# A change to a kernel

A Trainium2 kernel in raw Bass. Each change is traced through the code before it is run; then its result is given, and at the end why.

## The inputs

From the reference program:

~~~python
kernel_name = 'mk_xattn_ffn_d1_seqx_r2_2a8f8b'
~~~

The reference program's inputs, by name, type and shape:

~~~text
x: float32 [32, 256, 512]
ctx_1024: float32 [32, 256, 512]
mask_SxS2_bk0: bool [256, 256]
L0_xattn_wq: float32 [512, 512]
L0_xattn_bq: float32 [512]
L0_xattn_wk: float32 [512, 512]
L0_xattn_bk: float32 [512]
L0_xattn_wv: float32 [512, 512]
L0_xattn_bv: float32 [512]
L0_xattn_wo: float32 [512, 512]
L0_xattn_bo: float32 [512]
L0_ffn_w_gate: float32 [512, 8]
L0_ffn_c_fc: float32 [8, 512, 1536]
L0_ffn_c_proj: float32 [8, 768, 512]
~~~

## The kernel

This version passes the check below. Parts that the changes do not touch are left out, as marked.

~~~python
import concourse.bass as bass
from concourse import mybir
F32 = mybir.dt.float32
F32R = mybir.dt.float32r
BF16 = mybir.dt.bfloat16
I32 = mybir.dt.int32
U32 = mybir.dt.uint32
U8 = mybir.dt.uint8
ALU = mybir.AluOpType
ACT = mybir.ActivationFunctionType
X_AXIS = mybir.AxisListType.X
P = 128
BATCH, SEQ, D = 32, 256, 512
HEADS, DK = 16, 32
TILES = SEQ // P
DC = D // P
HPC = P // DK
TOKENS = BATCH * SEQ
EXPERTS, TOP_K, CAPACITY = 8, 2, 2048
DFF = 3 * D
GATE = DFF // 2
MC = GATE // P
SLOTS = CAPACITY // P
CHUNK = 512
CT = CHUNK // P
GROUPS = P // DK
QUARTERED = 16 * GROUPS * GROUPS
CHUNKS = CAPACITY // CHUNK
AHEAD = 2
PIECE = 2
PIECES = MC // PIECE
LN_EPS = 1e-5
MASKED = 1e9
OVER = float(1 << 20)
SCALE = float(DK) ** -0.5
RING = 8
PASSES = ((0, 0), (0, 1), (1, 0))
HALVES = 2
W_ORDER = (1, 0, 2, 3)
def need(eng, sem, value):
    if isinstance(value, int) and value <= 0:
        return
    eng.wait_ge(sem, value)
def is_step(n, number):
    return isinstance(n, int) and n == number
def settle(eng):
    eng.nop(nofuse=True)
def attention_block(nc, x, ctx_t, mask, w_attn, b_qk, b_v, b_o, w_gate, out, xn2_rows, table):
# ... lines 49 to 52 left out
    with ExitStack() as stack:
        def sb(name, shape, dt=F32):
            return stack.enter_context(nc.sbuf_tensor(name, shape, dt))
        def ps(name, shape):
            return stack.enter_context(nc.psum_tensor(name, shape, F32))
        def sem(name):
            return stack.enter_context(nc.semaphore(name))
# ... lines 60 to 70 left out
        ident = sb("ident", [P, P])
        before = sb("before", [P, P], BF16)
# ... lines 73 to 80 left out
        xt = [sb("xt_hi", [P, DC, SEQ], F32R), sb("xt_lo", [P, DC, SEQ], F32R)]
# ... lines 82 to 91 left out
        low = sb("low", [P, RING, TILES])
# ... lines 93 to 142 left out
        xt_hi_done = sem("xt_hi_done")
        xt_split = sem("xt_split")
# ... lines 145 to 191 left out
        STEPS = range(-2, BATCH + 3)
        def has(n):
            return 0 <= n < BATCH
        def load_c(eng, b):
            need(eng, ct_split, b * DC)
            settle(eng)
            eng.dma_start(cin[:, :, :], ctx_t[b]).then_inc(c_loaded, 16)
        def load_x(eng, b):
            need(eng, xn_ready, b - 1)
            need(eng, xbo_ready, (b - 1) * TILES)
            settle(eng)
            eng.dma_start(xin[:, b % 2, :, :], x_rows[b]).then_inc(x_loaded[b % 2], 16)
        with nc.Block() as block:
            @block.sync
            def _(sp):
                def load_w(i):
                    sp.dma_start(w_raw[i], w_attn[W_ORDER[i]]).then_inc(w_loaded[i], 16)
                def move(g):
                    need(sp, attended, g - 1)
                    if g == 0:
                        sp.wait_ge(w_split, 4)
                    for a in range(GROUPS):
                        settle(sp)
                        sp.wait_ge(turned, g // 2 * GROUPS + a + 1)
                        for j in range(GROUPS):
                            sp.dma_start(probs_m[a * DK:(a + 1) * DK, j, :],
                                         blocks[j * DK:(j + 1) * DK, a, :]).then_inc(moved, 16)
                load_x(sp, 0)
                load_c(sp, 0)
                load_w(0)
                sp.wait_ge(wg_cleared, 1)
                sp.dma_start(wg[:, :, 0:EXPERTS], w_gate).then_inc(setup_loaded, 16)
                sp.dma_start(bias_qk[:, :, :], b_qk).then_inc(setup_loaded, 16)
                sp.dma_start(bias_v[:, :], b_v).then_inc(setup_loaded, 16)
                sp.dma_start(bias_o[:, :], b_o).then_inc(setup_loaded, 16)
                sp.dma_start(mask_u8[:, :, :], mask.rearrange("(t p) k -> p t k", p=P)).then_inc(setup_loaded, 16)
                for i in range(1, 4):
                    load_w(i)
                sp.wait_ge(pool_const, 8)
                for e in range(EXPERTS):
                    sp.dma_start(table[e * CAPACITY:(e + 1) * CAPACITY, :].rearrange(
                        "(p s) r -> p s r", p=P), default_rec[:, :, :]).then_inc(defaults_stored, 16)
                sp.dma_start(out[TOKENS:TOKENS + P, :], zeros).then_inc(defaults_stored, 16)
                sp.dma_start(xn2_rows[TOKENS:TOKENS + P, :], zeros).then_inc(defaults_stored, 16)
                for g in range(0, BATCH * DC, 2):
                    move(g)
                sp.wait_ge(defaults_stored, 16 * (EXPERTS + 2))
                sp.wait_ge(x2_stored, 16 * BATCH)
                sp.wait_ge(xn2_stored, 16 * BATCH)
            @block.gpsimd
            def _(pool):
                nc.gpsimd.memset(wg[:, :, :], 0.0).then_inc(wg_cleared, 1)
                nc.gpsimd.memset(ident[:, :], 0.0).then_inc(pool_const, 1)
                nc.gpsimd.memset(before[:, :], 0.0).then_inc(pool_const, 1)
                nc.gpsimd.memset(zeros, 0.0).then_inc(pool_const, 1)
                nc.gpsimd.iota(default_rec[:, :, 0], pattern=[[0, SLOTS]], base=TOKENS,
                               channel_multiplier=1).then_inc(pool_const, 1)
                nc.gpsimd.iota(default_rec[:, :, 1], pattern=[[0, SLOTS]], base=0,
                               channel_multiplier=0).then_inc(pool_const, 1)
                nc.gpsimd.memset(half_pow[:, :], -0.5).then_inc(pool_const, 1)
                pool.wait_ge(pool_const, 6)
                nc.gpsimd.affine_select(out=ident[:, :], in_=ident[:, :], compare_op=ALU.not_equal, fill=1.0,
                                        base=0, pattern=[[-1, P]], channel_multiplier=1).then_inc(pool_const, 1)
                nc.gpsimd.affine_select(out=before[:, :], in_=before[:, :], compare_op=ALU.is_ge, fill=1.0,
                                        base=0, pattern=[[-1, P]], channel_multiplier=1).then_inc(pool_const, 1)
                nc.gpsimd.iota(expert_ids[:, :], pattern=[[1, EXPERTS]], base=0, channel_multiplier=0,
                               allow_small_or_imprecise_dtypes=True).then_inc(pool_const, 1)
                nc.gpsimd.iota(list_base[:, :, :], pattern=[[0, TILES], [CAPACITY, EXPERTS]], base=0,
                               channel_multiplier=0, allow_small_or_imprecise_dtypes=True).then_inc(pool_const, 1)
                nc.gpsimd.iota(tok_ids[:, :], pattern=[[P, TILES]], base=0, channel_multiplier=1,
                               allow_small_or_imprecise_dtypes=True).then_inc(pool_const, 1)
                nc.gpsimd.memset(sum_parts[:, :], 0.0).then_inc(sum_parts_ready, 1)
                for c in range(DC):
                    pool.wait_ge(sum_parts_ready, c + 1)
                    nc.gpsimd.affine_select(out=sum_parts[:, :], in_=sum_parts[:, :], compare_op=ALU.not_equal,
                                            fill=1.0, base=-c * DK, pattern=[[-1, EXPERTS]],
                                            channel_multiplier=1).then_inc(sum_parts_ready, 1)
                def records(b, i):
                    t, k = divmod(i, TOP_K)
                    pool.wait_ge(rec_ready, b + 1)
                    settle(pool)
                    nc.gpsimd.indirect_dma_start(
                        out=table[:, :],
                        out_offset=bass.IndirectOffsetOnAxis(ap=place_i[:, t, k:k + 1].bitcast(U32), axis=0),
                        in_=rec[:, t, k, :], in_offset=None, bounds_check=EXPERTS * CAPACITY - 1,
                        oob_is_err=False).then_inc(rec_stored, 16)
                def root(which, b, var_done, chain, rstd_done, used):
                    pool.wait_ge(var_done, b + 1)
                    need(pool, used, b)
                    settle(pool)
                    nc.gpsimd.tensor_scalar(shifted[:, which, :], moments[:, which, :, 1], LN_EPS, 0.0,
                                            ALU.add, ALU.add).then_inc(chain, 1)
                    pool.wait_ge(chain, b + 1)
                    nc.gpsimd.tensor_tensor(rstd[:, which, :], shifted[:, which, :], half_pow[:, :],
                                            ALU.pow).then_inc(rstd_done, 1)
                def split_c(b, c):
                    if c == 0:
                        pool.wait_ge(c_loaded, b * 16 + 16)
                        need(pool, v_full, TILES * (b - 1))
                        settle(pool)
                    nc.gpsimd.tensor_scalar(ct[0][:, b % 2, c, :], cin[:, c, :], 1.0, 1.0, ALU.mult,
                                            ALU.mult).then_inc(ct_hi_done, 1)
                    pool.wait_ge(ct_hi_done, b * DC + c + 1)
                    nc.gpsimd.tensor_tensor(ct[1][:, b % 2, c, :], cin[:, c, :],
                                            ct[0][:, b % 2, c, :].bitcast(F32),
                                            ALU.subtract).then_inc(ct_split, 1)
                def add_bias(b):
                    pool.wait_ge(x_loaded[b % 2], 16 * (b // 2 + 1))
                    if b == 0:
                        pool.wait_ge(setup_loaded, 80)
                        pool.wait_ge(defaults_stored, 16 * (EXPERTS + 2))
                    need(pool, x2_ready, b * TILES)
                    settle(pool)
                    for t in range(TILES):
                        nc.gpsimd.tensor_tensor(x_bo[:, t, :], xin[:, b % 2, t, :], bias_o[:, :],
                                                ALU.add).then_inc(xbo_ready, 1)
                def scale(g):
                    r = g % RING
                    pool.wait_ge(inverted, g + 1)
                    settle(pool)
                    for t in range(TILES):
                        last = nc.gpsimd.tensor_scalar(probs[:, r, t, :], probs[:, r, t, :],
                                                       row_inv[:, r, t:t + 1], 1.0, ALU.mult, ALU.mult)
                    last.then_inc(normed, 1)
# ... lines 316 to 343 left out
            def _(act):
                def weights_hi(i):
                    m = W_ORDER[i]
                    act.wait_ge(w_loaded[i], 16)
                    nc.scalar.activation(w_hi[:, m, :, :], w_raw[i], ACT.Copy,
                                         scale=1.0 if m else -SCALE).then_inc(w_hi_done, 1)
                def x_hi(b, t):
                    if t == 0:
                        need(act, q_full, b * 2)
                    act.wait_ge(xt_full, b * TILES + t + 1)
                    nc.scalar.copy(xt[0][:, :, t * P:(t + 1) * P], bank_a[:, :].rearrange(
                        "p (c i) -> p c i", c=DC)).then_inc(xt_hi_done, 1)
                def x2t_out(b, t):
                    if t == 0:
                        act.wait_ge(x2_stored, b * 16 + 16)
                    act.wait_ge(x2t_full, b * TILES + t + 1)
                    nc.scalar.copy(x2t[:, :, t * P:(t + 1) * P], bank_a[:, :].rearrange(
                        "p (c i) -> p c i", c=DC)).then_inc(x2t_ready, 1)
                def qk_out(which, b, half, bank):
                    act.wait_ge((q_full, k_full)[which], b * 2 + half + 1)
                    need(act, scored, (b - 1) * DC)
                    if b == 0:
                        act.wait_ge(dve_const, 4)
                        act.wait_ge(setup_loaded, 80)
                    for i in range(2):
                        m = half * 2 + i
                        nc.scalar.activation(qk[:, b % 2, which, m, :], bank[:, i * SEQ:(i + 1) * SEQ], ACT.Identity,
                                             bias=bias_qk[:, which, m:m + 1]).then_inc((q_ready, k_ready)[which], 1)
                def v_out(b, t):
                    act.wait_ge(v_full, b * TILES + t + 1)
                    if t == 0:
                        need(act, attended, (b - 1) * DC)
                    nc.scalar.copy(v[:, b % 2, t, :], (bank_b, bank_c)[t][:, :]).then_inc(v_ready, 1)
                def turned_out(g, r):
                    act.wait_ge(pe_turned, g // 2 * HPC + r + 1)
                    if r == 0:
                        need(act, attended, g - 1)
                    nc.scalar.copy(probs_t[:, r, :, :], scores_ps[r][:, :, :]).then_inc(pe_copied, 1)
                def attn_hi(g):
                    c = g % DC
                    act.wait_ge(attended, g // 2 * 2 + 2)
                    if c == 0:
                        need(act, wo_full, g // DC * TILES)
                    nc.scalar.activation(at[0][:, c, :], attn_ps[:, c % 2 * SEQ:(c % 2 + 1) * SEQ], ACT.Identity,
                                         bias=bias_v[:, c:c + 1]).then_inc(at_hi_done, 1)
                def exponents(g):
                    r = g % RING
                    act.wait_ge(masked, g + 1)
                    for t in range(TILES):
                        last = nc.scalar.activation(probs[:, r, t, :], probs[:, r, t, :],
                                                    ACT.Exp, scale=-1.0, bias=low[:, r, t:t + 1],
                                                    accum_out=row_sum[:, r, t:t + 1])
                    last.then_inc(exped, 1)
                def step(n):
# ... lines 398 to 433 left out
                    if late:
                        act.wait_ge(gate_full, n - 1)
                        need(act, logits_full, n - 2)
                        nc.scalar.copy(gate_parts[:, :], bank_a[:, 0:SEQ]).then_inc(gate_copied, 1)
                    if tail:
                        attn_hi(g - 2)
# ... lines 440 to 484 left out
            def _(dve):
                nc.vector.memset(ones[:, :], 1.0).then_inc(dve_const, 1)
                nc.vector.memset(members_before[:, :], 0.0).then_inc(dve_const, 1)
                ROUTE = 16
                def moments_of(which, b, source, chain, var_done):
                    for t in range(TILES):
                        nc.vector.bn_stats(stats[:, which, t, :], source[:, t, :]).then_inc(chain, 1)
                    dve.wait_ge(chain, (b + 1) * TILES)
                    settle(dve)
                    for t in range(TILES):
                        last = nc.vector.bn_aggr(moments[:, which, t, :], stats[:, which, t, :])
                    last.then_inc(var_done, 1)
                def normalise(which, source, dst, done):
                    for t in range(TILES):
                        last = nc.vector.tensor_scalar(dst[:, t, :], source[:, t, :], moments[:, which, t, 0:1],
                                                       rstd[:, which, t:t + 1], ALU.subtract, ALU.mult)
                    last.then_inc(done, 1)
                def normalise_x(b):
                    dve.wait_ge(ln1_rstd, b + 1)
                    need(dve, xt_full, b * TILES)
                    normalise(0, xin[:, b % 2], xn, xn_ready)
                def normalise_x2(b):
                    dve.wait_ge(ln2_rstd, b + 1)
                    need(dve, xn2_stored, b * 16)
                    need(dve, x2t_full, b * TILES)
                    normalise(1, x2, xn2, xn2_ready)
                def moments_x(b):
                    dve.wait_ge(x_loaded[b % 2], 16 * (b // 2 + 1))
                    settle(dve)
                    need(dve, xn_ready, b)
                    moments_of(0, b, xin[:, b % 2], ln1_step, ln1_var)
                def split_w(i):
                    m = W_ORDER[i]
                    dve.wait_ge(w_hi_done, i + 1)
                    nc.vector.scalar_tensor_tensor(w_lo[:, m, :, :], w_raw[i], 1.0 if m else -SCALE,
                                                   w_hi[:, m, :, :].bitcast(F32), ALU.mult,
                                                   ALU.subtract).then_inc(w_split, 1)
                def attn_lo(g):
                    c = g % DC
                    dve.wait_ge(at_hi_done, g // 2 * 2 + 2)
                    nc.vector.scalar_tensor_tensor(
                        at[1][:, c, :], attn_ps[:, c % 2 * SEQ:(c % 2 + 1) * SEQ], bias_v[:, c:c + 1],
                        at[0][:, c, :].bitcast(F32), ALU.add, ALU.subtract).then_inc(at_split, 1)
                def x_lo(b, t):
                    dve.wait_ge(xt_hi_done, b * TILES + t + 1)
                    nc.vector.tensor_tensor(xt[1][:, :, t * P:(t + 1) * P],
                                            bank_a[:, :].rearrange("p (c i) -> p c i", c=DC),
                                            xt[0][:, :, t * P:(t + 1) * P].bitcast(F32),
                                            ALU.subtract).then_inc(xt_split, 1)
                def mask_scores(g):
                    r = g % RING
# ... lines 536 to 548 left out
                def invert(g):
                    r = g % RING
                    dve.wait_ge(exped, g + 1)
                    nc.vector.reciprocal(row_inv[:, r, :], row_sum[:, r, :]).then_inc(inverted, 1)
                def turn(g, a):
                    dve.wait_ge(normed, (g + 1) * HPC)
                    if a == 0:
                        need(dve, moved, QUARTERED * (g // 2))
                    of = probs[:, g % 2 * HPC:g % 2 * HPC + HPC, :, :].rearrange("p h t k -> p (h t k)").rearrange(
                        "p (b a l) -> p b a l", a=GROUPS, l=DK)
                    nc.vector.transpose(blocks[:, a, :].rearrange("p (b l) -> p b l", l=DK),
                                        of[:, :, a, :]).then_inc(turned, 1)
                def x2_out(b, t):
                    dve.wait_ge(wo_full, b * TILES + t + 1)
                    if t == 0:
                        dve.wait_ge(xbo_ready, (b + 1) * TILES)
                        need(dve, logits_full, b)
                    nc.vector.tensor_tensor(x2[:, t, :], (bank_b, bank_c)[t][:, :], x_bo[:, t, :],
                                            ALU.add).then_inc(x2_ready, 1)
                def moments_x2(b):
                    dve.wait_ge(x2_ready, (b + 1) * TILES)
                    settle(dve)
                    need(dve, xn2_ready, b)
                    moments_of(1, b, x2, ln2_step, ln2_var)
                def logits_out(b):
                    dve.wait_ge(logits_full, b + 1)
                    need(dve, route_step, b * ROUTE)
                    nc.vector.tensor_copy(logits[:, :, :], bank_a[:, 0:TILES * EXPERTS].rearrange(
                        "p (t e) -> p t e", e=EXPERTS)).then_inc(logits_copied, 1)
                def route(b):
# ... lines 579 to 582 left out
                    for t in range(TILES):
                        nc.vector.max(top[:, t, :], logits[:, t, :]).then_inc(route_step, 1)
                    dve.wait_ge(route_step, base + 2)
                    settle(dve)
                    for t in range(TILES):
                        nc.vector.max_index(top_at[:, t, :], top[:, t, :],
                                            logits[:, t, :]).then_inc(route_step, 1)
                    nc.vector.tensor_tensor(fall[:, :, :], top[:, :, :],
                                            top[:, :, 0:1].to_broadcast([P, TILES, 8]),
                                            ALU.subtract).then_inc(fall_ready, 1)
                    dve.wait_ge(route_step, base + 4)
                    nc.vector.tensor_copy(top_id[:, :, :], top_at[:, :, 0:TOP_K]).then_inc(route_step, 1)
                    dve.wait_ge(route_step, base + 5)
                    for k in range(TOP_K):
                        nc.vector.tensor_tensor(
# ... lines 598 to 600 left out
                            ALU.is_equal).then_inc(route_step, 1)
                    dve.wait_ge(route_step, base + 7)
                    nc.vector.tensor_tensor(member[:, :, :], chosen[:, :, 0, :], chosen[:, :, 1, :],
                                            ALU.add).then_inc(member_ready, 1)
                def place_out(b):
                    dve.wait_ge(place_full, b + 1)
                    need(dve, rec_ready, b)
                    places = bank_a[:, 0:TILES * EXPERTS].rearrange("p (t e) -> p t e", e=EXPERTS)
                    nc.vector.tensor_scalar(over[:, :, :], places, float(CAPACITY), OVER, ALU.is_ge,
                                            ALU.mult).then_inc(route_step, 1)
                    nc.vector.tensor_tensor(place[:, :, :], places, list_base[:, :, :],
                                            ALU.add).then_inc(place_used, 1)
                def record(b):
# ... lines 614 to 618 left out
                    nc.vector.tensor_tensor(place[:, :, :], place[:, :, :], over[:, :, :],
                                            ALU.add).then_inc(route_step, 1)
                    dve.wait_ge(route_step, base + 1)
                    nc.vector.reciprocal(weight_inv[:, :], weight_sum[:, :]).then_inc(route_step, 1)
                    dve.wait_ge(route_step, base + 2)
                    for k in range(TOP_K):
                        last = nc.vector.tensor_tensor(place_k[:, :, k, :], chosen[:, :, k, :], place[:, :, :],
                                                       ALU.mult)
                    last.then_inc(place_step, 1)
                    dve.wait_ge(route_step, base + 3)
                    need(dve, rec_stored, b * 16 * TILES * TOP_K)
                    nc.vector.tensor_tensor(rec[:, :, :, 1].bitcast(F32), weight_exp[:, :, 0:TOP_K],
# ... lines 631 to 637 left out
                    dve.wait_ge(place_step, b * 2 + 2)
                    dve.wait_ge(route_step, base + 5)
                    nc.vector.tensor_copy(place_i[:, :, :], place_f[:, :, :]).then_inc(rec_ready, 1)
                    nc.vector.tensor_scalar(tok_ids[:, :], tok_ids[:, :], float(SEQ), None,
                                            ALU.add).then_inc(route_step, 1)
                    for t in range(TILES):
                        if t:
                            dve.wait_ge(route_step, base + 7)
                        nc.vector.tensor_tensor(members_before[:, :], members_before[:, :], member[:, t, :],
                                                ALU.add).then_inc(route_step, 1)
# ... lines 648 to 666 left out
                    def scores(g):
                        for r in range(HPC):
                            mask_scores(g * HPC + r)
                            if r >= 2:
                                invert(g * HPC + r - 2)
# ... lines 672 to 736 left out
            def _(pe):
                pe.wait_ge(pool_const, 11)
                def transposed(source, t, done):
                    for c in range(DC):
                        last = nc.tensor.transpose(bank_a[:, c * P:(c + 1) * P], source[:, t, c * P:(c + 1) * P],
                                                   ident[:, :])
                    last.then_inc(done, 1)
                def x_turn(b, t):
                    pe.wait_ge(xn_ready, b + 1)
                    if t:
                        pe.wait_ge(xt_split, b * TILES + 1)
                    else:
                        need(pe, logits_copied, b - 2)
                        need(pe, xt_split, b * TILES)
                    transposed(xn, t, xt_full)
                def x2_turn(b, t):
                    pe.wait_ge(xn2_ready, b + 1)
                    if t:
                        pe.wait_ge(x2t_ready, b * TILES + 1)
                    else:
                        need(pe, place_used, b)
                        if b == 0:
                            pe.wait_ge(xt_split, 3 * TILES)
                    transposed(xn2, t, x2t_full)
                def probs_turn(g, r):
                    if r == 0:
                        pe.wait_ge(normed, (g + 1) * HPC)
                    if g + 1 < BATCH * DC:
                        pe.wait_ge(masked, (g + 1) * HPC + r + 1)
                    for u in range(TILES):
                        for t in range(TILES):
                            last = nc.tensor.transpose(scores_ps[r][:, u, t * P:(t + 1) * P],
                                                       probs[:, (g * HPC + r) % RING, t, u * P:(u + 1) * P],
                                                       ident[:, :])
                    last.then_inc(pe_turned, 1)
                def columns(bank, i, m, matrix, rhs):
                    first = True
                    for c in range(DC):
                        for a, b in PASSES:
                            last = nc.tensor.matmul(bank[:, i * SEQ:(i + 1) * SEQ],
                                                    w_parts[a][:, matrix, c, m * P:(m + 1) * P], rhs[b][:, c, :],
                                                    start=first, stop=(c == DC - 1 and (a, b) == PASSES[-1]))
                            first = False
                    return last
                def rows(bank, matrix, lhs, t, done, half, split=None, base=0):
                    chunks = range(half * DC // HALVES, (half + 1) * DC // HALVES)
                    first = half == 0
                    for c in chunks:
                        if split is not None:
                            pe.wait_ge(split, base + c + 1)
                        for a, b in PASSES:
                            last = nc.tensor.matmul(bank[:, :], lhs[a][:, c, t * P:(t + 1) * P],
# ... lines 789 to 793 left out
                def attend(g):
# ... lines 795 to 798 left out
                    else:
                        pe.wait_ge(moved, QUARTERED * (g // 2 + 1))
                        need(pe, at_split, g)
                        of = probs_m[:, :, :].rearrange("p j (h t u l) -> p h u t j l", h=HPC, t=TILES, u=TILES)
# ... lines 803 to 823 left out
                def keys(b, m):
                    bank = (bank_b, bank_c)[m // 2]
                    if m == 0:
                        if b == 0:
                            pe.wait_ge(w_split, 1)
                        pe.wait_ge(ct_split, (b + 1) * DC)
                        need(pe, v_ready, (b - 1) * TILES + 1)
                    if m == 2:
                        need(pe, v_ready, b * TILES)
                    last = columns(bank, m % 2, m, 1, [part[:, b % 2, :, :] for part in ct])
                    if m % 2:
                        last.then_inc(k_full, 1)
                def queries(b, m):
                    bank = (bank_b, bank_c)[m // 2]
                    if m == 0:
                        if b == 0:
                            pe.wait_ge(w_split, 2)
                        pe.wait_ge(xt_split, (b + 1) * TILES)
                    if m % 2 == 0:
                        if b >= 2:
# ... lines 844 to 849 left out
                def values(b, t, half):
                    if half == 0:
                        if b == 0:
                            pe.wait_ge(w_split, 3)
                        if t == 0:
                            pe.wait_ge(ct_split, (b + 1) * DC)
                        pe.wait_ge(q_ready, b * DC + 2 * t + 2)
                    rows((bank_b, bank_c)[t], 2, [part[:, b % 2] for part in ct], t, v_full, half)
                def outputs(b, t, half):
                    if half == 0:
                        if b == 0 and t == 0:
                            pe.wait_ge(w_split, 4)
                        if has(b + 2):
                            pe.wait_ge(k_ready, (b + 2) * DC + 2 * t + 2)
                        elif has(b + 1):
                            pe.wait_ge(v_ready, (b + 1) * TILES + t + 1)
                        else:
                            pe.wait_ge(x2_ready, (b - 1) * TILES + t + 1)
                    rows((bank_b, bank_c)[t], 3, at, t, wo_full, half, at_split, b * DC)
                def gate(b):
                    if b == 0:
                        pe.wait_ge(setup_loaded, 80)
                        pe.wait_ge(dve_const, 6)
                    pe.wait_ge(x2t_ready, (b + 1) * TILES)
                    for c in range(DC):
                        last = nc.tensor.matmul(bank_a[c * DK:(c + 1) * DK, 0:SEQ], wg[:, c, :],
                                                x2t[:, c, :], start=True, stop=True)
                    last.then_inc(gate_full, 1)
                def gate_sum(b):
                    if b == 0:
                        pe.wait_ge(sum_parts_ready, DC + 1)
                    pe.wait_ge(gate_copied, b + 1)
                    for t in range(TILES):
                        last = nc.tensor.matmul(bank_a[:, t * EXPERTS:(t + 1) * EXPERTS],
                                                gate_parts[:, t * P:(t + 1) * P], sum_parts[:, :],
                                                start=True, stop=True)
                    last.then_inc(logits_full, 1)
                def places(b):
                    pe.wait_ge(member_ready, b + 1)
                    if has(b + 3):
                        pe.wait_ge(xt_split, (b + 4) * TILES)
                    need(pe, route_step, b * 16)
                    for t in range(TILES):
# ... lines 893 to 965 left out
def expert_block(nc, c_fc, c_proj, out, xn2_rows, table):
    from contextlib import ExitStack
    with ExitStack() as stack:
        def sb(name, shape, dt=F32):
            return stack.enter_context(nc.sbuf_tensor(name, shape, dt))
        def ps(name, shape):
            return stack.enter_context(nc.psum_tensor(name, shape, F32))
        def sem(name):
            return stack.enter_context(nc.semaphore(name))
        fc_raw = sb("fc_raw", [P, DC * 2, GATE])
        fc = [sb("fc_hi", [P, DC * 2, GATE], F32R), sb("fc_lo", [P, DC * 2, GATE], F32R)]
        pj_raw = sb("pj_raw", [P, MC, D])
        pj = [sb("pj_hi", [P, MC, D], F32R), sb("pj_lo", [P, MC, D], F32R)]
        lists = sb("lists", [P, EXPERTS, SLOTS, 2], I32)
        gather_ids = sb("gather_ids", [P, SLOTS, 2], I32)
        recs = sb("recs", [P, SLOTS, 2], I32)
        xg = sb("xg", [P, 2, CT, D])
        x_quarters = sb("x_quarters", [P, CT, GROUPS, P])
        x_turned = sb("x_turned", [P, CHUNK])
        xt = [sb("xe_hi", [P, 2, DC, CHUNK], F32R), sb("xe_lo", [P, 2, DC, CHUNK], F32R)]
        act_part = sb("act_part", [P, 2, CHUNK])
        hidden = sb("hidden", [P, 2, CHUNK])
        ht = [sb("ht_hi", [P, MC, CHUNK], F32R), sb("ht_lo", [P, MC, CHUNK], F32R)]
        y = sb("y", [P, CT, D])
        def x_turn(later, c):
            return (x_turned[:, :], hidden[:, 0, :], hidden[:, 1, :], act_part[:, 0, :])[0 if later else c]
        a_ps = [ps(f"a_ps{i}", [P, CHUNK]) for i in range(2)]
        g_ps = [ps(f"g_ps{i}", [P, CHUNK]) for i in range(2)]
        y_ps = [ps(f"y_ps{i}", [P, D]) for i in range(2)]
        lists_loaded = sem("lists_loaded")
        fc_loaded = [sem(f"fc_loaded{j}") for j in range(PIECES)]
        pj_loaded = sem("pj_loaded")
        fc_hi_done = sem("fc_hi_done")
        fc_split = sem("fc_split")
        pj_hi_done = sem("pj_hi_done")
        pj_split = sem("pj_split")
        ids_ready = sem("ids_ready")
        recs_ready = sem("recs_ready")
        gathered = [sem(f"gathered{i}") for i in range(2)]
        quartered = sem("quartered")
        x_turned_done = sem("x_turned_done")
        xt_hi_done = sem("xe_hi_done")
        xt_split = sem("xe_split")
        up_done = sem("up_done")
        silu_done = sem("silu_done")
        gated = sem("gated")
        ht_hi_done = sem("ht_hi_done")
        ht_split = sem("ht_split")
        down_done = sem("down_done")
        y_ready = sem("y_ready")
        added = sem("added")
        def experts(eng, expert):
            expert(0, False)
            with eng.Fori(1, EXPERTS - 1) as e:
                expert(e, False)
            expert(EXPERTS - 1, True)
        with nc.Block() as block:
            @block.sync
            def _(sp):
                sp.dma_start(lists[:, :, :, :], table.rearrange("(e p s) r -> p e s r", p=P, s=SLOTS)).then_inc(
                    lists_loaded, 16)
                def load_fc(e, j):
                    cols = slice(j * PIECE * P, (j + 1) * PIECE * P)
                    sp.dma_start(fc_raw[:, :, cols], c_fc[e].rearrange(
                        "p c (h i) -> p (c h) i", h=2)[:, :, cols]).then_inc(fc_loaded[j], 16)
                def quarter(q):
                    e, i = divmod(q, CHUNKS)
                    sp.wait_ge(gathered[i % 2], e * (8 * CT * CHUNKS) + 16 * CT * (i // 2 + 1))
                    need(sp, x_turned_done, q * DC)
                    settle(sp)
                    for j in range(GROUPS):
                        for a in range(GROUPS):
                            sp.dma_start(x_quarters[a * DK:(a + 1) * DK, :, j, :],
                                         xg[j * DK:(j + 1) * DK, i % 2, :, a * P:(a + 1) * P]).then_inc(quartered, 16)
                load_fc(0, 0)
                quarter(0)
                for j in range(1, PIECES):
                    load_fc(0, j)
                sp.dma_start(pj_raw[:, :, :], c_proj[0]).then_inc(pj_loaded, 16)
                for q in range(EXPERTS * CHUNKS - 1):
                    quarter(q + 1)
                    e, i = divmod(q, CHUNKS)
                    if e + 1 < EXPERTS:
                        if i < PIECES:
                            sp.wait_ge(fc_split, (e + 1) * MC)
                        else:
                            sp.wait_ge(pj_split, (e + 1) * MC)
                        sp.wait_ge(up_done, q * MC + MC // 2)
                        settle(sp)
                        if i < PIECES:
                            load_fc(e + 1, i)
                        else:
                            sp.dma_start(pj_raw[:, :, :], c_proj[e + 1]).then_inc(pj_loaded, 16)
            @block.gpsimd
            def _(pool):
                pool.wait_ge(lists_loaded, 16)
                def gather(q, e, i):
                    par = i % 2
                    rows = slice(i * CT, (i + 1) * CT)
                    if is_step(e, 0):
                        pass
                    elif i // 2:
                        pool.wait_ge(gathered[par], e * (8 * CT * CHUNKS))
                    else:
                        pool.wait_ge(gathered[par], e * (8 * CT * CHUNKS) - 16 * CT)
                    nc.gpsimd.tensor_copy(gather_ids[:, rows, :], lists[:, e, rows, :]).then_inc(ids_ready, 1)
                    pool.wait_ge(ids_ready, q + 1)
                    need(pool, quartered, (q - 1) * QUARTERED)
                    settle(pool)
                    for t in range(CT):
                        nc.gpsimd.indirect_dma_start(
                            out=xg[:, par, t, :], out_offset=None, in_=xn2_rows[:, :],
                            in_offset=bass.IndirectOffsetOnAxis(
                                ap=gather_ids[:, i * CT + t, 0:1].bitcast(U32), axis=0)).then_inc(gathered[par], 16)
                gather(0, 0, 0)
                gather(1, 0, 1)
                def expert(e, final):
                    for i in range(CHUNKS):
                        q = e * CHUNKS + i
                        if i < CHUNKS - AHEAD:
                            gather(q + AHEAD, e, i + AHEAD)
                        elif not final:
                            gather(q + AHEAD, e + 1, i + AHEAD - CHUNKS)
                        if i == 0:
                            need(pool, added, e * (16 * SLOTS))
                            settle(pool)
                            nc.gpsimd.tensor_copy(recs[:, :, :], lists[:, e, :, :]).then_inc(recs_ready, 1)
                            pool.wait_ge(recs_ready, e + 1)
                            settle(pool)
                        for t in range(CT):
                            need(pool, y_ready, q * CT + t + 1)
                            settle(pool)
                            need(pool, added, q * (16 * CT) + 16 * t)
                            settle(pool)
                            nc.gpsimd.indirect_dma_start(
                                out=out[:, :],
                                out_offset=bass.IndirectOffsetOnAxis(
                                    ap=recs[:, i * CT + t, 0:1].bitcast(U32), axis=0),
                                in_=y[:, t, :], in_offset=None, compute_op=ALU.add).then_inc(added, 16)
                experts(pool, expert)
                need(pool, added, 16 * EXPERTS * SLOTS)
            @block.scalar
            def _(act):
                def fc_hi(e, m):
                    act.wait_ge(fc_loaded[m // PIECE], e * 16 + 16)
                    need(act, up_done, e * (CHUNKS * MC) + (m + 1 - MC))
                    cols = slice(m * P, (m + 1) * P)
                    nc.scalar.copy(fc[0][:, :, cols], fc_raw[:, :, cols]).then_inc(fc_hi_done, 1)
                def pj_hi(e, k):
                    act.wait_ge(pj_loaded, e * 16 + 16)
                    need(act, down_done, e * SLOTS)
                    nc.scalar.copy(pj[0][:, k, :], pj_raw[:, k, :]).then_inc(pj_hi_done, 1)
                def turn(q, par, c):
                    need(act, up_done, (q - 1) * MC)
                    act.wait_ge(x_turned_done, q * DC + c + 1)
                    nc.scalar.copy(xt[0][:, par, c, :], x_turn(0 if is_step(q, 0) else 1, c)).then_inc(xt_hi_done, 1)
                fc_hi(0, 0)
                for c in range(DC):
                    turn(0, 0, c)
                for m in range(1, MC):
                    fc_hi(0, m)
                def expert(e, final):
                    for i in range(CHUNKS):
                        q = e * CHUNKS + i
                        for m in range(MC):
                            if i == 0:
                                pj_hi(e, m)
                            if m >= MC - DC and (i < CHUNKS - 1 or not final):
                                turn(q + 1, (i + 1) % 2, m - (MC - DC))
                            need(act, up_done, q * MC + m + 1)
                            need(act, gated, q * MC + m - 1)
                            nc.scalar.activation(act_part[:, m % 2, :], a_ps[m % 2][:, :],
                                                 ACT.Silu).then_inc(silu_done, 1)
                            need(act, gated, q * MC + m + 1)
                            need(act, down_done, q * CT)
                            nc.scalar.copy(ht[0][:, m, :], hidden[:, m % 2, :]).then_inc(ht_hi_done, 1)
                        for t in range(CT):
                            if i == CHUNKS - 1 and not final and t < MC // 2:
                                fc_hi(e + 1, 2 * t)
                                fc_hi(e + 1, 2 * t + 1)
                            need(act, down_done, q * CT + t + 1)
                            need(act, added, q * (16 * CT))
                            act.wait_ge(recs_ready, e + 1)
                            nc.scalar.activation(y[:, t, :], y_ps[t % 2][:, :], ACT.Copy,
                                                 scale=recs[:, i * CT + t, 1:2].bitcast(F32)).then_inc(y_ready, 1)
                experts(act, expert)
            @block.vector
            def _(dve):
                def low(dst, source, hi, done):
                    nc.vector.tensor_tensor(dst, source, hi.bitcast(F32), ALU.subtract).then_inc(done, 1)
                def fc_lo(e, m):
                    dve.wait_ge(fc_hi_done, e * MC + m + 1)
                    cols = slice(m * P, (m + 1) * P)
                    low(fc[1][:, :, cols], fc_raw[:, :, cols], fc[0][:, :, cols], fc_split)
                def turn(q, par, c):
                    if c == 0:
                        dve.wait_ge(quartered, q * QUARTERED + QUARTERED)
                    if not is_step(q, 0):
                        dve.wait_ge(xt_split, q * DC + c)
                    nc.vector.transpose(x_turn(0 if is_step(q, 0) else 1, c).rearrange("p (g l) -> p g l", l=DK),
                                        x_quarters[:, :, :, c * DK:(c + 1) * DK].rearrange(
                                            "p t j l -> p (t j) l")).then_inc(x_turned_done, 1)
                def turn_lo(q, par, c):
                    dve.wait_ge(xt_hi_done, q * DC + c + 1)
                    low(xt[1][:, par, c, :], x_turn(0 if is_step(q, 0) else 1, c), xt[0][:, par, c, :], xt_split)
                fc_lo(0, 0)
                for c in range(DC):
                    turn(0, 0, c)
                    if c:
                        turn_lo(0, 0, c - 1)
                turn_lo(0, 0, DC - 1)
                for m in range(1, MC):
                    fc_lo(0, m)
                def expert(e, final):
                    for i in range(CHUNKS):
                        q = e * CHUNKS + i
                        for m in range(MC):
                            if i == 0:
                                dve.wait_ge(pj_hi_done, e * MC + m + 1)
                                low(pj[1][:, m, :], pj_raw[:, m, :], pj[0][:, m, :], pj_split)
                            if m >= MC - DC and (i < CHUNKS - 1 or not final):
                                turn(q + 1, (i + 1) % 2, m - (MC - DC))
                            dve.wait_ge(silu_done, q * MC + m + 1)
                            nc.vector.tensor_tensor(hidden[:, m % 2, :], act_part[:, m % 2, :], g_ps[m % 2][:, :],
                                                    ALU.mult).then_inc(gated, 1)
                            dve.wait_ge(ht_hi_done, q * MC + m + 1)
                            low(ht[1][:, m, :], hidden[:, m % 2, :], ht[0][:, m, :], ht_split)
                            if m >= MC - DC and (i < CHUNKS - 1 or not final):
                                turn_lo(q + 1, (i + 1) % 2, m - (MC - DC))
                        if i == CHUNKS - 1 and not final:
                            for m in range(MC):
                                fc_lo(e + 1, m)
                experts(dve, expert)
            @block.tensor
            def _(pe):
                def expert(e, final):
                    for i in range(CHUNKS):
                        q = e * CHUNKS + i
                        need(pe, xt_split, q * DC + DC)
                        for m in range(MC):
                            if i == 0:
                                pe.wait_ge(fc_split, e * MC + m + 1)
                            need(pe, gated, q * MC + m - 1)
                            for bank, half in ((a_ps[m % 2], 0), (g_ps[m % 2], 1)):
                                first = True
                                for c in range(DC):
                                    for a, b in PASSES:
                                        last = nc.tensor.matmul(bank[:, :],
                                                                fc[a][:, c * 2 + half, m * P:(m + 1) * P],
                                                                xt[b][:, i % 2, c, :], start=first,
                                                                stop=(c == DC - 1 and (a, b) == PASSES[-1]))
                                        first = False
                            last.then_inc(up_done, 1)
                        if i == 0:
                            pe.wait_ge(pj_split, e * MC + MC)
                        for t in range(CT):
                            need(pe, y_ready, q * CT + t - 1)
                            first = True
                            for m in range(MC):
                                if t == 0:
                                    pe.wait_ge(ht_split, q * MC + m + 1)
                                for a, b in PASSES:
                                    last = nc.tensor.matmul(y_ps[t % 2][:, :], ht[a][:, m, t * P:(t + 1) * P],
                                                            pj[b][:, m, :], start=first,
                                                            stop=(m == MC - 1 and (a, b) == PASSES[-1]))
                                    first = False
                            last.then_inc(down_done, 1)
                experts(pe, expert)
def build(nc, x, ctx_t, mask, w_attn, b_qk, b_v, b_o, w_gate, c_fc, c_proj, out):
    xn2_rows = nc.dram_tensor("xn2_rows", [TOKENS + P, D], F32, kind="Internal").ap()
    table = nc.dram_tensor("table", [EXPERTS * CAPACITY, 2], I32, kind="Internal").ap()
    attention_block(nc, x, ctx_t, mask, w_attn, b_qk, b_v, b_o, w_gate, out, xn2_rows, table)
    expert_block(nc, c_fc, c_proj, out, xn2_rows, table)
def kernel(**inputs):
# ... lines 1240 to 1242 left out
    def rows_to_partitions(a, chunks):
        a = a.reshape(a.shape[:-2] + (chunks, P, a.shape[-1]))
        return np.ascontiguousarray(np.swapaxes(a, -3, -2))
# ... lines 1246 to 1262 left out
    args = [nc.dram_tensor(f"in_{n}", a.shape, mybir.dt.from_np(a.dtype), kind="ExternalInput").ap()
            for n, a in arrays.items()]
    out = nc.dram_tensor("out", [TOKENS + P, D], F32, kind="ExternalOutput").ap()
# ... lines 1266 to 1269 left out
~~~

## The check

Each version is built for the chip and then run in the instruction-level simulator with its race detector on. The run must end, and the outputs must be finite and agree with the reference within bounds. A version can fail by a data race, a semaphore race, a deadlock, NaN or inf, wrong values, a read of memory that it has not written, or a refusal by the build. The simulator fills memory that was never written with NaN and refuses most reads of bytes that still belong to an earlier tile.

## Change 1, to the kernel above

~~~diff
--- before.py
+++ after.py
@@ -987,10 +987,11 @@
         hidden = sb("hidden", [P, 2, CHUNK])
         ht = [sb("ht_hi", [P, MC, CHUNK], F32R), sb("ht_lo", [P, MC, CHUNK], F32R)]
         y = sb("y", [P, CT, D])
-        def x_turn(later, c):
-            return (x_turned[:, :], hidden[:, 0, :], hidden[:, 1, :], act_part[:, 0, :])[0 if later else c]
+        ident = act_part[:, 0, 0:P]
+        x_first = x_quarters.rearrange("p t c (a l) -> p t c a l", l=DK)
         a_ps = [ps(f"a_ps{i}", [P, CHUNK]) for i in range(2)]
         g_ps = [ps(f"g_ps{i}", [P, CHUNK]) for i in range(2)]
+        first_ps = a_ps + g_ps
         y_ps = [ps(f"y_ps{i}", [P, D]) for i in range(2)]
         lists_loaded = sem("lists_loaded")
         fc_loaded = [sem(f"fc_loaded{j}") for j in range(PIECES)]
@@ -1003,6 +1004,9 @@
         recs_ready = sem("recs_ready")
         gathered = [sem(f"gathered{i}") for i in range(2)]
         quartered = sem("quartered")
+        ident_ready = sem("ident_ready")
+        first_ordered = [sem(f"first_ordered{i}") for i in range(2)]
+        first_turned = sem("first_turned")
         x_turned_done = sem("x_turned_done")
         xt_hi_done = sem("xe_hi_done")
         xt_split = sem("xe_split")
@@ -1031,14 +1035,15 @@
                 def quarter(q):
                     e, i = divmod(q, CHUNKS)
                     sp.wait_ge(gathered[i % 2], e * (8 * CT * CHUNKS) + 16 * CT * (i // 2 + 1))
-                    need(sp, x_turned_done, q * DC)
+                    need(sp, x_turned_done, (q - 1) * DC)
                     settle(sp)
                     for j in range(GROUPS):
                         for a in range(GROUPS):
                             sp.dma_start(x_quarters[a * DK:(a + 1) * DK, :, j, :],
                                          xg[j * DK:(j + 1) * DK, i % 2, :, a * P:(a + 1) * P]).then_inc(quartered, 16)
                 load_fc(0, 0)
-                quarter(0)
+                sp.wait_ge(gathered[0], 16 * CT)
+                settle(sp)
                 for j in range(1, PIECES):
                     load_fc(0, j)
                 sp.dma_start(pj_raw[:, :, :], c_proj[0]).then_inc(pj_loaded, 16)
@@ -1058,6 +1063,10 @@
                             sp.dma_start(pj_raw[:, :, :], c_proj[e + 1]).then_inc(pj_loaded, 16)
             @block.gpsimd
             def _(pool):
+                nc.gpsimd.memset(ident, 0.0).then_inc(ident_ready, 1)
+                pool.wait_ge(ident_ready, 1)
+                nc.gpsimd.affine_select(out=ident, in_=ident, compare_op=ALU.not_equal, fill=1.0,
+                                        base=0, pattern=[[-1, P]], channel_multiplier=1).then_inc(ident_ready, 1)
                 pool.wait_ge(lists_loaded, 16)
                 def gather(q, e, i):
                     par = i % 2
@@ -1070,7 +1079,9 @@
                         pool.wait_ge(gathered[par], e * (8 * CT * CHUNKS) - 16 * CT)
                     nc.gpsimd.tensor_copy(gather_ids[:, rows, :], lists[:, e, rows, :]).then_inc(ids_ready, 1)
                     pool.wait_ge(ids_ready, q + 1)
-                    need(pool, quartered, (q - 1) * QUARTERED)
+                    if is_step(q, 2):
+                        pool.wait_ge(first_turned, DC)
+                    need(pool, quartered, (q - 2) * QUARTERED)
                     settle(pool)
                     for t in range(CT):
                         nc.gpsimd.indirect_dma_start(
@@ -1117,11 +1128,20 @@
                     nc.scalar.copy(pj[0][:, k, :], pj_raw[:, k, :]).then_inc(pj_hi_done, 1)
                 def turn(q, par, c):
                     need(act, up_done, (q - 1) * MC)
-                    act.wait_ge(x_turned_done, q * DC + c + 1)
-                    nc.scalar.copy(xt[0][:, par, c, :], x_turn(0 if is_step(q, 0) else 1, c)).then_inc(xt_hi_done, 1)
+                    act.wait_ge(x_turned_done, (q - 1) * DC + c + 1)
+                    nc.scalar.copy(xt[0][:, par, c, :], x_turned[:, :]).then_inc(xt_hi_done, 1)
+                def first_order(t):
+                    act.wait_ge(gathered[0], 16 * CT)
+                    nc.scalar.copy(x_first[:, t], xg[:, 0, t, :].rearrange("p (a c l) -> p c a l", c=DC, l=DK)).then_inc(
+                        first_ordered[0], 1)
+                def first_turn(c):
+                    act.wait_ge(first_turned, c + 1)
+                    nc.scalar.copy(xt[0][:, 0, c, :], first_ps[c][:, :]).then_inc(xt_hi_done, 1)
                 fc_hi(0, 0)
+                for t in range(0, CT, 2):
+                    first_order(t)
                 for c in range(DC):
-                    turn(0, 0, c)
+                    first_turn(c)
                 for m in range(1, MC):
                     fc_hi(0, m)
                 def expert(e, final):
@@ -1159,21 +1179,26 @@
                     low(fc[1][:, :, cols], fc_raw[:, :, cols], fc[0][:, :, cols], fc_split)
                 def turn(q, par, c):
                     if c == 0:
-                        dve.wait_ge(quartered, q * QUARTERED + QUARTERED)
-                    if not is_step(q, 0):
-                        dve.wait_ge(xt_split, q * DC + c)
-                    nc.vector.transpose(x_turn(0 if is_step(q, 0) else 1, c).rearrange("p (g l) -> p g l", l=DK),
+                        dve.wait_ge(quartered, q * QUARTERED)
+                    dve.wait_ge(xt_split, q * DC + c)
+                    nc.vector.transpose(x_turned[:, :].rearrange("p (g l) -> p g l", l=DK),
                                         x_quarters[:, :, :, c * DK:(c + 1) * DK].rearrange(
                                             "p t j l -> p (t j) l")).then_inc(x_turned_done, 1)
                 def turn_lo(q, par, c):
                     dve.wait_ge(xt_hi_done, q * DC + c + 1)
-                    low(xt[1][:, par, c, :], x_turn(0 if is_step(q, 0) else 1, c), xt[0][:, par, c, :], xt_split)
+                    low(xt[1][:, par, c, :], x_turned[:, :], xt[0][:, par, c, :], xt_split)
+                def first_order(t):
+                    dve.wait_ge(gathered[0], 16 * CT)
+                    nc.vector.tensor_copy(x_first[:, t], xg[:, 0, t, :].rearrange(
+                        "p (a c l) -> p c a l", c=DC, l=DK)).then_inc(first_ordered[1], 1)
+                def first_lo(c):
+                    dve.wait_ge(xt_hi_done, c + 1)
+                    low(xt[1][:, 0, c, :], first_ps[c][:, :], xt[0][:, 0, c, :], xt_split)
                 fc_lo(0, 0)
+                for t in range(1, CT, 2):
+                    first_order(t)
                 for c in range(DC):
-                    turn(0, 0, c)
-                    if c:
-                        turn_lo(0, 0, c - 1)
-                turn_lo(0, 0, DC - 1)
+                    first_lo(c)
                 for m in range(1, MC):
                     fc_lo(0, m)
                 def expert(e, final):
@@ -1198,6 +1223,12 @@
                 experts(dve, expert)
             @block.tensor
             def _(pe):
+                pe.wait_ge(ident_ready, 2)
+                for c in range(DC):
+                    for t in range(CT):
+                        pe.wait_ge(first_ordered[t % 2], t // 2 + 1)
+                        last = nc.tensor.transpose(first_ps[c][:, t * P:(t + 1) * P], x_quarters[:, t, c, :], ident)
+                    last.then_inc(first_turned, 1)
                 def expert(e, final):
                     for i in range(CHUNKS):
                         q = e * CHUNKS + i
~~~

### Trace

**Step 1. Hunks in order.**
- Allocation: the `x_turn` helper goes. `ident = act_part[:, 0, 0:P]`, `x_first` (a view of `x_quarters`) and `first_ps = a_ps + g_ps` (four banks) come in. No new bytes are allocated.
- Semaphores: `ident_ready`, `first_ordered[0..1]` and `first_turned` are added.
- SP: in `quarter`, the wait on `x_turned_done` goes from `q * DC` to `(q - 1) * DC`. `quarter(0)` is replaced by a wait on `gathered[0]` for 64.
- Pool: the identity is built in `act_part`. `gather` waits on `first_turned` at q = 2 and on `quartered` at `(q - 2) * QUARTERED`.
- ACT: `turn` is rebased by one chunk; `first_order` (even t) and `first_turn` are new.
- DVE: `turn` and `turn_lo` are rebased; `first_order` (odd t) and `first_lo` are new.
- PE: 16 transposes `x_quarters[:, t, c, :]` -> `first_ps[c]`, with `first_turned` incremented four times.

**Step 2. Layout of the first chunk: does it match the weight order?** The old path put `xg[j*32+r, t, a*128+k]` at `x_quarters[a*32+r, t, j, k]`, and the 32x32 transpose of columns c*32.. then gave partition a*32+l the feature a*128 + c*32 + l. The new path copies `"p (a c l) -> p c a l"`, so position (c, a*32+l) holds feature a*128+c*32+l, and the full 128x128 transpose sends it to partition a*32+l of `first_ps[c]`. The token column is t*128+p in both. The values agree. The shapes on both sides are [128, 4, 4, 32].

**Step 3. The identity.** The memset gives `ident_ready` 1, Pool waits for 1, the select gives 2, and PE waits for 2. The Trainium skill's GPSIMD page says consecutive Pool instructions are no barrier between cores; the wait between the two supplies the order. When is `act_part[:, 0]` overwritten? By the first Silu, after `need(act, up_done, 1)`. That increment sits on a matmul behind all 16 transposes, and the skill's TensorE page says MATMULs complete in program order. Closed.

**Step 4. PSUM.** `first_ps[c]` is one [128, 512] fp32 bank, filled by four transposes in fp32, which accumulate nothing. ACT reads bank c after `first_turned` c+1; DVE reads it after `xt_hi_done` c+1, so the two readers do not overlap in that bank. PE meanwhile works in banks c+1 and up. The first real matmul into `a_ps[0]` waits `xt_split` 4, after all four `first_lo`. Two PSUM readers plus SBUF: `low` takes one PSUM input and one SBUF input, which is legal. All reads are behind writes.

**Step 5. Rebased counts.** `xt_hi_done` and `xt_split` each still get 4 from chunk 0. `turn(1, 1, 0)` on DVE waits `quartered` 256, which is the 16 DMAs of `quarter(1)` at 16 each, and `xt_split` 4. ACT `turn(1)` waits `x_turned_done` 1. For q = 5, DVE waits 1280 = five quarterings (q 1 to 5), and ACT waits 17 to 20, matching turns 1 to 5. The last chunk, q = 31, waits `quartered` 31 * 256, the total issued. The counts agree.

**Step 6. `xg` reuse.** `gather(2)` overwrites parity 0, last read by `first_order`. Pool waits `first_turned` 4, which follows all transposes and hence all four `first_order` copies. `gather(3)` overwrites parity 1, read by `quarter(1)`, and waits `quartered` 256. `gather(4)` waits 512, the end of `quarter(2)`. Closed. Every `gathered[0]` wait for 64 can only be met by the first four gathers, because the fifth is issued after `first_turned`.

**Step 7. `x_quarters` reuse: who holds `quarter(1)` back until chunk 0 has left the buffer?** SP runs: `load_fc(0, 0)`, wait `gathered[0]` >= 64, the other `load_fc(0, j)`, the `pj_raw` load, then the loop at q = 0 with `quarter(1)`. There e = 0 and i = 1, so the wait is `gathered[1]` >= 0 + 64 * 1 = 64. That is met by `gather(1, 0, 1)`, which Pool issues right after `gather(0, 0, 0)` and which waits only for `ids_ready` 2; `(1 - 2) * QUARTERED` is negative, so `need` returns. Next comes `need(sp, x_turned_done, (q - 1) * DC)` = 0, and `need` returns for `value <= 0`. `settle` is only a nop. The 16 DMAs then write all of `x_quarters`.

The other side: ACT writes `x_first[:, 0]` and `[:, 2]`, DVE writes t = 1 and 3, and PE reads all of it in 16 transposes. Does any of these precede the DMAs through a semaphore SP waits on? ACT and DVE wait `gathered[0]` 64, the same event SP waits on, so they start alongside SP, and behind `fc_hi(0, 0)` / `fc_lo(0, 0)` as well. `first_turned` is awaited by Pool only at q = 2 and by ACT; SP never waits on it. `first_ordered` is awaited by PE alone. The wait removed with `quarter(0)` was the old `x_turned_done` 4 for q = 1, and it has no successor.

**Step 8. Could the earlier SP loads give the order?** `load_fc` and the `pj_raw` load carry no SP wait on their own completion, and the skill's DMA page says completion is not FIFO per issuing engine. Their issue proves nothing about ACT, DVE or PE. In the other direction, `gather(2)` waits `first_turned`, but `quarter(1)` needs parity 1's first 64 only, not `gather(2)`. Nothing orders the DMA writes against the copies (write after write) or the transposes (write after read).

**Step 9. Later chunks.** `quarter(2)` waits `x_turned_done` 4, the four transposes of chunk 1 on DVE; `quarter(3)` waits 8. These are sound, so only chunk 1 is exposed.

**Step 10. Deadlock and build.** PE waits Pool's identity and both `first_ordered`; ACT and DVE wait only gathers and `fc_loaded`, so no cycle appears. `x_quarters.rearrange` acts on the tensor itself, a form the programming model offers. The copies and transposes use legal memories.

**Step 11. Weighing.** The one fault found is the missing order between `quarter(1)` and chunk 0's use of `x_quarters`. The accesses are unordered on every schedule, so a race detector should report it; wrong values would be its consequence, met later. The forecast is a data race on `x_quarters`.

Verdict before the run: it fails with a data race (chance of passing: 4 in 100).

### Result

The version failed with a data race.

~~~text
RaceCondition: Single-core race (core 0)
WRITE(x_quarters) without proper synchronization with prior op READ(x_quarters) which is PE instruction #8545, but this WRITE is only synchronized with PE instructions through #8544. The current op is SDMA packets on HWDGE queue of SP (qSPDynamicHW) engines 0,1,2,3,4,5,6,7,8,9,10,11,12,13,14,15 (#1050 on engine 0).
Prior Instruction I-30188 :  PE Matmult wait:S[first_ordered0]>=1 out=[dt.float32@a_ps0_set:[[512, 128], [1, 128]]] in=[dt.float32@act_part_set:[[1024, 128], [1, 128]], dt.float32@x_quarters_set:[[2048, 128], [1, 128]]] start_tensor_calc=True stop_tensor_calc=True is_transpose=True tile_size=(128, 128) tile_position=(0, 0) 
Current Instruction I-27078 :  SP DMACopy out=[dt.float32@x_quarters_set:[[2048, 32], [512, 4], [1, 128]]] in=[dt.float32@xg_set+2048:[[4096, 32], [512, 4], [1, 128]]] queue=qSPDynamicHW mode=Copy oob_is_err=True cce_op=AluOpType.bypass single_packet=False ant_dge_precooked=False  update:S[quartered]+=16
~~~

## Trying a fix

Steps 7 and 8 found this fault: the SP DMACopy I-27078, with `update:S[quartered]+=16`, is from `quarter(1)`; PE #8545, waiting `first_ordered0` >= 1, is the first chunk-0 transpose. SP is ordered only through #8544. `quarter(1)` must wait for `first_turned` to reach `DC`.

~~~diff
--- before.py
+++ after.py
@@ -1036,4 +1036,6 @@
                     e, i = divmod(q, CHUNKS)
                     sp.wait_ge(gathered[i % 2], e * (8 * CT * CHUNKS) + 16 * CT * (i // 2 + 1))
+                    if is_step(q, 1):
+                        sp.wait_ge(first_turned, DC)
                     need(sp, x_turned_done, (q - 1) * DC)
                     settle(sp)
~~~

The fourth `first_turned` increment follows all 16 transposes, and they follow all four `first_order` copies, so one wait covers both hazards. Those transposes need only the identity, `fc_loaded[0]` and the first gathers, all available before `quarter(1)`, so no cycle forms. Later counts stay unchanged. The remaining risk is a second fault hidden behind this race, such as one in the PSUM hand-over or the aliased identity; the recount finds none. Chance of passing: 92 in 100.

The patched version passed the check.

The pass confirms that the wait on `first_turned` removes the reported race and builds no deadlock; the patched version was not run on a chip. It cures the fault and gives up the unsafe overlap. One wait just before SP's loop over `quarter(q + 1)` would serve too. The forecast's "all available before `quarter(1)`" is too strong: `fc_loaded[0]`'s load is issued by then, but SP has not waited for it.

## Why change 1 failed

The deciding rule comes from the code and the Trainium skill's architecture overview: engines run in parallel, and only semaphores order them. Before the change, `quarter(1)` waited for `x_turned_done` 4, which held SP until DVE had finished its transposes out of `x_quarters`. A chip would be exposed as well: chunk 1 could overwrite chunk 0 before PE reads it. Not run.

The trace in hindsight. The forecast was right. Step 7 decided it, by putting q = 1 into the rebased wait and finding 0 with no other wait on PE.

Step 7 misplaces the lost wait: "removed with `quarter(0)`". The 4 belonged to `quarter(1)` and was lost by rebasing `q * DC` to `(q - 1) * DC`; in `quarter(0)` that wait was 0.

Step 10 says "ACT and DVE wait only gathers and `fc_loaded`". DVE also waits on `fc_hi_done` and `xt_hi_done`, and ACT's `first_turn` waits on `first_turned`. These waits still form no cycle.

Step 1 says "`turn` and `turn_lo` are rebased". In `turn_lo` the wait on `xt_hi_done` at `q * DC + c + 1` is unchanged; only its source operand changes, to `x_turned[:, :]`.

The result confirms the race with the PE read. The write-after-write against the copies is not named by the message. The patched version's pass supports steps 2 to 6.

To carry over. When a first iteration is moved to another engine and counts are shifted by one, evaluate each rebased wait at the first remaining trip: where it becomes 0, the buffer's next writer must be ordered after the new readers in another way, for example by a wait on their semaphore, unless another wait already does so.
